# Attention stage, vector engine: per-hazard semaphores in place of drains, and fewer cross-engine waits in take_best, weigh and finish

A Trainium2 kernel in raw Bass, reviewed for correctness before it was run.

## The reference

~~~python
import numpy as np
import jax
import jax.numpy as jnp
def _softmax(x, axis=-1):
    return jax.nn.softmax(x, axis=axis)
def _gelu(x):
    return jax.nn.gelu(x, approximate=True)
def _silu(x):
    return jax.nn.silu(x)
def _sigmoid(x):
    return jax.nn.sigmoid(x)
def _layernorm(x, axis=-1, eps=1e-05):
    m = jnp.mean(x, axis=axis, keepdims=True)
    v = jnp.var(x, axis=axis, keepdims=True)
    return (x - m) / jnp.sqrt(v + eps)
def _scatter_add(tgt, idx, src, axis=0):
    return tgt.at[idx].add(src)
def _segment_sum(src, seg, n):
    return jax.ops.segment_sum(src, seg, n)
kernel_name = 'mk_gnn_resnorm_d4_gnn_r8_872fdf'
def setup_inputs(seed: int=0):
    np.random.seed(seed)
    _w = jnp.asarray
    def _rec_inputs():
        import jax
        import jax.numpy as jnp
        _gk = jax.random.key(seed)
        x = -7.329e-05 + 0.9999 * jax.random.normal(jax.random.fold_in(_gk, 1), (1250, 1024), jnp.float32)
        _s = jax.random.randint(jax.random.fold_in(_gk, 2), (10000,), 0, 1250, jnp.int32)
        _d = jax.random.randint(jax.random.fold_in(_gk, 3), (10000,), 0, 1250, jnp.int32)
        _loop = jnp.arange(1250, dtype=jnp.int32)
        src = jnp.concatenate([_s, _d, _loop])
        dst = jnp.concatenate([_d, _s, _loop])
        _o = jnp.argsort(dst, stable=True)
        src = src[_o]
        dst = dst[_o]
        edge_weight = -0.000130211 + 0.031236 * jax.random.normal(jax.random.fold_in(_gk, 13), (21250,), jnp.float32)
        return (x, src, dst, edge_weight)
    x, src, dst, edge_weight = _rec_inputs()
    def _L0_gnn_setup():
        import jax, jax.numpy as jnp
        import numpy as np
        INDIM = 1024
        OUTDIM = 1024
        NNZ = 8192
        N = 6250
        key = jax.random.key(seed)
        k1, k2, k3, k4, k5 = jax.random.split(key, 5)
        x = jax.random.normal(k1, (N, INDIM), dtype=jnp.float32)
        stdv = np.sqrt(6.0 / (INDIM + OUTDIM))
        nnz_weight = jax.random.uniform(k2, (NNZ,), dtype=jnp.float32, minval=-stdv, maxval=stdv)
        bias = jax.random.normal(k3, (OUTDIM,), dtype=jnp.float32) * 0.02
        row = jax.random.randint(k4, (NNZ,), 0, OUTDIM, dtype=jnp.int64)
        col = jax.random.randint(k5, (NNZ,), 0, INDIM, dtype=jnp.int64)
        edge_index = jnp.stack([row, col])
        return {'x': x, 'nnz_weight': nnz_weight, 'bias': bias, 'edge_index': edge_index}
    _L0_gnn_all = _L0_gnn_setup()
    _L0_gnn_in = {k: v for k, v in _L0_gnn_all.items() if k in ('bias',)}
    del _L0_gnn_all
    def _L1_gnn_setup():
        import jax, jax.numpy as jnp
        import numpy as np
        N = 2500
        E = 40000
        IN = 1024
        HID = 256
        H = 4
        D = HID // H
        OUT = 1024
        EPS = 1e-06
        NEG_SLOPE = 0.2
        key = jax.random.key(seed)
        ks = jax.random.split(key, 8)
        x = jax.random.normal(ks[0], (N, IN), dtype=jnp.float32)
        edge_index = jax.random.randint(ks[1], (2, E), 0, N, dtype=jnp.int64)
        s = 0.02
        return {'x': x, 'edge_index': edge_index, 'rms_w': jnp.ones((IN,), dtype=jnp.float32), 'W_down': jax.random.normal(ks[2], (IN, HID), dtype=jnp.float32) * s, 'Wl': jax.random.normal(ks[3], (HID, HID), dtype=jnp.float32) * s, 'Wr': jax.random.normal(ks[4], (HID, HID), dtype=jnp.float32) * s, 'att': jax.random.normal(ks[5], (H, D), dtype=jnp.float32) * s, 'W_up': jax.random.normal(ks[6], (HID, OUT), dtype=jnp.float32) * s}
    _L1_gnn_all = _L1_gnn_setup()
    _L1_gnn_in = {k: v for k, v in _L1_gnn_all.items() if k in ('rms_w', 'W_down', 'Wl', 'Wr', 'att', 'W_up')}
    del _L1_gnn_all
    def _L2_gnn_setup():
        import jax, jax.numpy as jnp
        import numpy as np
        N_NODES = 1250
        N_EDGES = 20000
        DIM = 1024
        key = jax.random.key(seed)
        k1, k2, k3 = jax.random.split(key, 3)
        x = jax.random.normal(k1, (N_NODES, DIM), dtype=jnp.float32)
        edge_index = jax.random.randint(k2, (2, N_EDGES), 0, N_NODES, dtype=jnp.int64)
        W = jax.random.normal(k3, (DIM, DIM), dtype=jnp.float32) * (1.0 / np.sqrt(DIM))
        b = jnp.zeros((DIM,), dtype=jnp.float32)
        return {'x': x, 'edge_index': edge_index, 'W': W, 'b': b}
    _L2_gnn_all = _L2_gnn_setup()
    _L2_gnn_in = {k: v for k, v in _L2_gnn_all.items() if k in ('W', 'b')}
    del _L2_gnn_all
    def _L3_gnn_setup():
        import jax, jax.numpy as jnp
        import numpy as np
        N_NODES = 3125
        N_EDGES = 50000
        D = 1024
        def _sage_layer(h, edge_src, edge_dst, deg_inv, W_self, W_neigh, b):
            msg = h[edge_src]
            agg = jax.ops.segment_sum(msg, edge_dst, num_segments=h.shape[0])
            mean = agg * deg_inv[:, None]
            return h @ W_self + mean @ W_neigh + b
        key = jax.random.key(seed)
        ks = jax.random.split(key, 8)
        s = 1.0 / np.sqrt(D)
        return {'x': jax.random.normal(ks[0], (N_NODES, D), dtype=jnp.float32), 'edge_src': jax.random.randint(ks[1], (N_EDGES,), 0, N_NODES, dtype=jnp.int32), 'edge_dst': jax.random.randint(ks[2], (N_EDGES,), 0, N_NODES, dtype=jnp.int32), 'W_self0': jax.random.normal(ks[3], (D, D), dtype=jnp.float32) * s, 'W_neigh0': jax.random.normal(ks[4], (D, D), dtype=jnp.float32) * s, 'b0': jnp.zeros((D,), dtype=jnp.float32), 'W_self1': jax.random.normal(ks[5], (D, D), dtype=jnp.float32) * s, 'W_neigh1': jax.random.normal(ks[6], (D, D), dtype=jnp.float32) * s, 'b1': jnp.zeros((D,), dtype=jnp.float32)}
    _L3_gnn_all = _L3_gnn_setup()
    _L3_gnn_in = {k: v for k, v in _L3_gnn_all.items() if k in ('W_self0', 'W_neigh0', 'b0', 'W_self1', 'W_neigh1', 'b1')}
    del _L3_gnn_all
    return {'x': x, 'src': src, 'dst': dst, 'edge_weight': edge_weight, 'L0_gnn_bias': _L0_gnn_in['bias'], 'L1_gnn_rms_w': _L1_gnn_in['rms_w'], 'L1_gnn_W_down': _L1_gnn_in['W_down'], 'L1_gnn_Wl': _L1_gnn_in['Wl'], 'L1_gnn_Wr': _L1_gnn_in['Wr'], 'L1_gnn_att': _L1_gnn_in['att'], 'L1_gnn_W_up': _L1_gnn_in['W_up'], 'L2_gnn_W': _L2_gnn_in['W'], 'L2_gnn_b': _L2_gnn_in['b'], 'L3_gnn_W_self0': _L3_gnn_in['W_self0'], 'L3_gnn_W_neigh0': _L3_gnn_in['W_neigh0'], 'L3_gnn_b0': _L3_gnn_in['b0'], 'L3_gnn_W_self1': _L3_gnn_in['W_self1'], 'L3_gnn_W_neigh1': _L3_gnn_in['W_neigh1'], 'L3_gnn_b1': _L3_gnn_in['b1']}
def reference(x, src, dst, edge_weight, L0_gnn_bias, L1_gnn_rms_w, L1_gnn_W_down, L1_gnn_Wl, L1_gnn_Wr, L1_gnn_att, L1_gnn_W_up, L2_gnn_W, L2_gnn_b, L3_gnn_W_self0, L3_gnn_W_neigh0, L3_gnn_b0, L3_gnn_W_self1, L3_gnn_W_neigh1, L3_gnn_b1):
    import jax
    import jax.numpy as jnp
    def _L0_gnn_ref(x, nnz_weight, bias, edge_index):
        import jax, jax.numpy as jnp
        import numpy as np
        INDIM = 1024
        OUTDIM = 1024
        NNZ = 8192
        N = 6250
        row, col = (edge_index[0], edge_index[1])
        W = jnp.zeros((OUTDIM, INDIM), dtype=nnz_weight.dtype).at[row, col].add(nnz_weight)
        return x @ W.T + bias
    def _L1_gnn_ref(x, edge_index, rms_w, W_down, Wl, Wr, att, W_up):
        import jax, jax.numpy as jnp
        import numpy as np
        N = 2500
        E = 40000
        IN = 1024
        HID = 256
        H = 4
        D = HID // H
        OUT = 1024
        EPS = 1e-06
        NEG_SLOPE = 0.2
        n = x.shape[0]
        ms = jnp.mean(jnp.square(x), axis=-1, keepdims=True)
        x = x * jax.lax.rsqrt(ms + EPS) * rms_w
        x = x @ W_down
        loop = jnp.arange(n, dtype=edge_index.dtype)
        src = jnp.concatenate([edge_index[0], loop])
        dst = jnp.concatenate([edge_index[1], loop])
        xl = (x @ Wl).reshape(n, H, D)
        xr = (x @ Wr).reshape(n, H, D)
        msg = xl[src] + xr[dst]
        act = jnp.where(msg > 0, msg, NEG_SLOPE * msg)
        e = jnp.einsum('ehd,hd->eh', act, att)
        m = jax.ops.segment_max(e, dst, num_segments=n)
        p = jnp.exp(e - m[dst])
        denom = jax.ops.segment_sum(p, dst, num_segments=n)
        alpha = p / (denom[dst] + 1e-16)
        out = jax.ops.segment_sum(alpha[..., None] * xl[src], dst, num_segments=n)
        out = out.reshape(n, HID)
        return out @ W_up
    def _L2_gnn_ref(x, edge_index, W, b):
        import jax, jax.numpy as jnp
        import numpy as np
        N_NODES = 1250
        N_EDGES = 20000
        DIM = 1024
        n = x.shape[0]
        loops = jnp.arange(n, dtype=edge_index.dtype)
        src = jnp.concatenate([edge_index[0], loops])
        dst = jnp.concatenate([edge_index[1], loops])
        deg = jax.ops.segment_sum(jnp.ones_like(dst, dtype=x.dtype), dst, num_segments=n)
        dinv = jnp.where(deg > 0, jax.lax.rsqrt(deg), jnp.zeros_like(deg))
        norm = dinv[src] * dinv[dst]
        h = x @ W
        msg = h[src] * norm[:, None]
        out = jax.ops.segment_sum(msg, dst, num_segments=n) + b
        return jax.nn.relu(out)
    def _L3_gnn_ref(x, edge_src, edge_dst, W_self0, W_neigh0, b0, W_self1, W_neigh1, b1):
        import jax, jax.numpy as jnp
        import numpy as np
        N_NODES = 3125
        N_EDGES = 50000
        D = 1024
        def _sage_layer(h, edge_src, edge_dst, deg_inv, W_self, W_neigh, b):
            msg = h[edge_src]
            agg = jax.ops.segment_sum(msg, edge_dst, num_segments=h.shape[0])
            mean = agg * deg_inv[:, None]
            return h @ W_self + mean @ W_neigh + b
        N = x.shape[0]
        deg = jax.ops.segment_sum(jnp.ones_like(edge_dst, dtype=x.dtype), edge_dst, num_segments=N)
        deg_inv = 1.0 / jnp.maximum(deg, 1.0)
        h = jax.nn.relu(_sage_layer(x, edge_src, edge_dst, deg_inv, W_self0, W_neigh0, b0))
        out = _sage_layer(h, edge_src, edge_dst, deg_inv, W_self1, W_neigh1, b1)
        return out
    edge_index = jnp.stack([src, dst])
    x = _layernorm(x + _L0_gnn_ref(x, edge_weight, L0_gnn_bias, edge_index), axis=-1)
    x = _layernorm(x + _L1_gnn_ref(x, edge_index, L1_gnn_rms_w, L1_gnn_W_down, L1_gnn_Wl, L1_gnn_Wr, L1_gnn_att, L1_gnn_W_up), axis=-1)
    x = _layernorm(x + _L2_gnn_ref(x, edge_index, L2_gnn_W, L2_gnn_b), axis=-1)
    x = _layernorm(x + _L3_gnn_ref(x, src, dst, L3_gnn_W_self0, L3_gnn_W_neigh0, L3_gnn_b0, L3_gnn_W_self1, L3_gnn_W_neigh1, L3_gnn_b1), axis=-1)
    return x
_drawn_inputs = setup_inputs
def setup_inputs(seed=0):
    import zlib
    import numpy as np
    out = dict(_drawn_inputs(seed))
    spreads = {'L1_gnn_rms_w': (1.0, 0.6),
     'L2_gnn_b': (0.0, 0.1),
     'L3_gnn_b0': (0.0, 0.1),
     'L3_gnn_b1': (0.0, 0.1)}
    factors = {'L1_gnn_W_down': 3.25,
     'L1_gnn_Wl': 3.272,
     'L1_gnn_Wr': 8.0,
     'L1_gnn_att': 8.0,
     'L1_gnn_W_up': 3.268}
    for name, (base, spread) in spreads.items():
        noise = np.random.default_rng([zlib.crc32(name.encode()), seed]).standard_normal(out[name].shape)
        drawn = base * np.exp(spread * noise) if base else spread * noise
        out[name] = jnp.asarray(drawn.astype(out[name].dtype))
    for name, factor in factors.items():
        out[name] = (out[name] * factor).astype(out[name].dtype)
    return out
~~~

## The kernel before

This version passed the check below.

Parts that the change does not touch are left out, as marked.

~~~python
from contextlib import ExitStack
import concourse.bass as bass
from concourse import mybir
DT = mybir.dt
F32, F32R, I32 = DT.float32, DT.float32r, DT.int32
ALU = mybir.AluOpType
ACT = mybir.ActivationFunctionType
AX = mybir.AxisListType
P = 128
NODES, EDGES = 1250, 21250
FEAT, HID, HEADS = 1024, 256, 4
HEAD_DIM = HID // HEADS
BLOCKS = -(-NODES // P)
ROWS = BLOCKS * P
KB = FEAT // P
HALF = 512
PART = P // 2
QUAD = HALF // P
PAIR = 2 * P
SUB = 55
SUBS = -(-NODES // SUB)
SUB_TILES = 8
WINDOW = SUB_TILES * P
GROUP = 32
ROW_GROUPS = 6
FINE = 8
ROW_FINES = GROUP // FINE * ROW_GROUPS
ROW_EDGES = GROUP * ROW_GROUPS
ROUNDS = -(-P * ROW_EDGES // WINDOW)
EDGES_HELD = (ROUNDS + 1) * WINDOW + P * ROW_EDGES
CELL = 11
CELL_VIEW = 2 * P
CELL_COLS = CELL * BLOCKS
BATCH = 4
BATCHES = -(-NODES // (CELL * BATCH))
CELLS = BATCH * BATCHES
WEIGHT_BATCHES = -(-FEAT // (CELL * BATCH))
CELL_ROUNDS = -(-P * ROW_EDGES // CELL_VIEW)
FIELDS = 3
KH = HID // P
QUADS = SUB_TILES // QUAD
FAR_EDGE = 32768.0
NO_NODE = 4 * ROWS
EPS = 1e-5
RMS_EPS = 1e-6
SLOPE = 0.2
BOUND = 40.0
BIG_ROOT = 2.0 ** 50
class Memory:
    def __init__(self, nc, ctx, stage):
        self.nc, self.ctx, self.stage, self.named, self.gathered = nc, ctx, stage, [], []
    def sb(self, name, shape, dtype=F32, side=None):
        return self.ctx.enter_context(self.nc.sbuf_tensor(f"{self.stage}_{name}", shape, dtype, side=side))
    def ps(self, name, shape):
        return self.ctx.enter_context(self.nc.psum_tensor(f"{self.stage}_{name}", shape, F32))
    def sem(self, name):
        self.named.append(self.ctx.enter_context(self.nc.semaphore(f"{self.stage}_{name}")))
# ... lines 58 to 72 left out
def setup(nc, io, g, edge_fields):
    with ExitStack() as ctx:
# ... lines 75 to 136 left out
        def _(dve):
# ... lines 138 to 182 left out
            for n in range(2):
                nc.vector.tensor_reduce(found[n][:, 0:CELLS], cell_hit[:, n], AX.X, ALU.max).then_inc(found_ready, 1)
            nc.vector.tensor_reduce(fine_spans[:, 0, :], dst_held[:, :, :], AX.X, ALU.min)
            nc.vector.tensor_reduce(fine_spans[:, 1, :], dst_held[:, :, :], AX.X, ALU.max)
# ... lines 187 to 200 left out
            nc.vector.tensor_reduce(found[2][:, 0:2 * SUBS], sub_hit[:, :, :, :].rearrange("p t s g -> p (t s) g"),
                                    AX.X, ALU.max).then_inc(found_ready, 1)
            dve.wait_ge(found_turned, 3)
            nc.vector.tensor_reduce(most[2][:, :], found_t[2][:, :], AX.X, ALU.max).then_inc(most_ready, 1)
            nc.vector.tensor_copy(g["ident_r"][:, :], g["ident"][:, :])
            nc.vector.tensor_copy(g["node"][:, :], node_i[:, :])
# ... lines 207 to 268 left out
def build_graph(nc, g, edge_fields, wt_d, w_hi, w_lo, xt_first, xt_d):
    COUNT_LAG, FILL = 1, 8
# ... lines 271 to 274 left out
    with nc.Fori(0, rounds), ExitStack() as ctx:
# ... lines 276 to 336 left out
        def _(dve):
# ... lines 338 to 342 left out
            nc.vector.tensor_scalar(fields[:, :, 1], fields[:, :, 1], P - 1, None, ALU.bitwise_and)
            nc.vector.tensor_tensor(key, key, src_high[:, :], ALU.add).then_inc(key_made, 1)
            dve.drain()
            nc.vector.tensor_copy(part, fields[:, :, 1]).then_inc(part_made, 1)
# ... lines 347 to 366 left out
            def add_counts(b):
# ... lines 368 to 370 left out
                nc.vector.tensor_tensor(held, count_ps[b % 2][:, :].rearrange("p (n a) -> p a n", a=BLOCKS),
                                        held.bitcast(F32), ALU.add).then_inc(added, 1)
            def add_weights(b):
                held = g["weights_held"][0:CELL_COLS, b, :]
                dve.wait_ge(cells_done, b + 1)
                nc.vector.tensor_tensor(held, weight_ps[b % 2][:, :], held, ALU.add).then_inc(weight_out, 1)
            for b in range(BATCHES):
                make_hot(b)
# ... lines 379 to 484 left out
class WeightSplit:
    def __init__(self, m, name, dram, width, blocks=KB, scale=None):
        self.dram, self.width, self.blocks, self.scale = dram, width, blocks, scale
        self.slots = blocks
# ... lines 489 to 494 left out
    def load(self, sp):
        for k in range(self.blocks):
            if k >= self.slots:
                sp.wait_ge(self.raw_free, k - self.slots + 1)
            sp.dma_start(self.raw[:, k % self.slots, :], self.dram[k * P:(k + 1) * P, :])\
                .then_inc(self.raw_ready[k % self.slots], 16)
    def high(self, act, nc, blocks=None):
        for k in blocks or range(self.blocks):
            act.wait_ge(self.raw_ready[k % self.slots], 16 * (k // self.slots + 1))
# ... lines 504 to 513 left out
    def wait(self, pe, k):
        pe.wait_ge(self.raw_free, k + 1)
def product(nc, out, hi, lo, split, width=FEAT):
    step = min(width, HALF)
    for k in range(split.blocks):
        split.wait(nc.tensor, k)
        for t, (x, w) in enumerate(((hi, split.hi), (hi, split.lo), (lo, split.hi))):
            for a in range(0, width, step):
# ... lines 522 to 545 left out
def front_stage(nc, g, io, w_hi, w_lo, xt_first, x1_d, xl_d, xr_d, loop_d, best, summed, first_src, dst_wide):
    EARLY, CLEAR, LAST_FILL = BLOCKS - 3, 4, 48
    LAST_ROW, OWN_ROWS = (BLOCKS - 1) * P, 56
    with ExitStack() as ctx:
# ... lines 550 to 586 left out
        def own_messages(engine, first, end, heads):
            for h in heads:
                own_xl = bass.AP(xl_d.tensor, first * SUB * HID + h * HEAD_DIM,
                                 [[HID, OWN_ROWS], [SUB * HID, end - first], [1, HEAD_DIM]])
                engine.dma_start(summed[0:OWN_ROWS, first:end, h, 0:HEAD_DIM], own_xl).then_inc(g["own_loaded"], 16)
        def own_scores(engine, first, end, nodes=PART):
            for t in range(2):
# ... lines 594 to 677 left out
        def _(pe):
            def multiply(tile, half):
                u = tile % 2
                passes = [(part, k) for part in range(3) for k in range(KB)]
# ... lines 682 to 805 left out
        def _(dve):
# ... lines 807 to 813 left out
            def add_bias(tile):
                u = tile % 2
                dve.wait_ge(x_ready[u], 16 * (tile // 2 + 1))
                nc.vector.tensor_tensor(x[:, u, :], x[:, u, :], bias[:, :], ALU.add).then_inc(s["bias_added"], 1)
            def finish(tile):
                u = tile % 2
# ... lines 820 to 824 left out
                dve.wait_ge(s["multiplied"], tile + 1)
                nc.vector.tensor_tensor(y[:, u, :], y_ps[:, :], x[:, u, :], ALU.add).then_inc(s["y_ps_free"], 1)
                dve.drain()
                norm.program(dve, nc, y[:, u, :], y[:, u, :], tile + 1).then_inc(s["normed"], 1)
            def scale_down(tile):
# ... lines 830 to 834 left out
                if tile >= 1:
                    dve.wait_ge(s["down_turned"], tile)
                nc.vector.tensor_scalar(down[:, :], down_ps[:, :], rms[:, u, 1:2], None, ALU.mult)\
                    .then_inc(s["down_ready"], 1)
            def take_turned(tile):
# ... lines 840 to 848 left out
            def take_heads(tile):
# ... lines 850 to 853 left out
                dve.wait_ge(s["xl_ready"], tile + 1)
                nc.vector.tensor_tensor(loop_sum[:, :], xr_ps[:, :], xl[:, u, :], ALU.add)\
                    .then_inc(s["xr_ready"], 1)
                dve.drain()
                nc.vector.scalar_tensor_tensor(out=loop_sum[:, :], in0=loop_sum[:, :], scalar=SLOPE,
                                               in1=loop_sum[:, :], op0=ALU.mult, op1=ALU.max)
                dve.drain()
                nc.vector.tensor_tensor(loop_sum[:, :], loop_sum[:, :], att_row[:, :], ALU.mult)
                dve.drain()
                nc.vector.tensor_reduce(loop_score[:, u, :].rearrange("p (t k) -> p k t", t=2),
                                        loop_sum[:, :].rearrange("p (k t d) -> p k t d", k=KH, t=2),
                                        AX.X, ALU.add).then_inc(s["xr_whole"], 1)
            split_x(0)
            for k in range(KB):
# ... lines 868 to 872 left out
            for tile in range(BLOCKS + 2):
# ... lines 874 to 881 left out
                if tile == 0:
                    for split in (w, left, right):
                        split.low(dve, nc)
                    dve.wait_ge(s["att_ready"], 16)
                    add_bias(1)
# ... lines 887 to 897 left out
def attention_stage(nc, g, src_d, dst_d, xl_d, xr_d, best, summed, x1_d, mixed_d, fetched, first_src, dst_wide):
    UNITS = QUADS * KH
    LAST = SUBS * UNITS
    FIRST_FILL, LAST_FILL = 32, 24
    RAWS = len(fetched.raw)
    FETCH_VISITS, SPLIT_VISITS = (4, 4, 5, 5, 6, 9, 12, 15, 18, 21), (5, 6, 8, 9, 11, 12, 14, 15, 17, 18)
    STORE_LAG, AHEAD_VISIT, AHEAD_NEEDS = 5, 17, -(-len(fetched.mixed) * P // SUB)
    rounds = nc.values_load(g["rounds"][0:1, 1:2], min_val=1, max_val=ROUNDS)
    with nc.Fori(0, rounds) as again, ExitStack() as ctx:
        m = Memory(nc, ctx, "attention")
        def slots(name, shape, dtype=F32, n=2):
            return [m.sb(f"{name}{s}", shape, dtype) for s in range(n)]
        src = [first_src] + slots("src", [P, SUB_TILES], I32)
        dst = slots("dst", [P, SUB_TILES], I32, 4)
        wide = [dst_wide, m.sb("dst_wide1", [P, WINDOW], I32)]
        xr = slots("xr", [P, HID], F32R, 3)
        got = slots("got", [P, SUB_TILES, HID], F32, 3)
        hot_t = slots("hot_t", [P, WINDOW], F32R, 3)
        scaled = slots("scaled", [P, HALF])
        bent = slots("bent", [P, HALF], F32, 3)
        far = slots("far", [P, WINDOW], F32, 3)
        score_rows = m.sb("score_rows", [P, HALF], F32R)
        apart = slots("apart", [P, HALF], F32, QUADS)
        unit_max = slots("unit_max", [P, QUADS, KH])
        new_best = slots("new_best", [P, KH], F32R)
        fall = slots("fall", [P, KH])
        shift = slots("shift", [P, P + 2 * HEADS], F32R)
        shifted_rows = m.sb("shifted_rows", [P, HALF])
        clamped = m.sb("clamped", [P, QUAD, QUADS * HEADS])
        keep = slots("keep", [SUB, HEADS])
        hot = slots("hot", [P, SUB_TILES + 1, SUB])
        weighted = slots("weighted", [P, SUB_TILES, HEADS, HEAD_DIM + 1])
        inverse = m.sb("inverse", [SUB, HEADS])
        mixed = slots("mixed", [SUB, HID])
        nothing = m.sb("nothing", [ROWS - SUB * SUBS, HEAD_DIM])
        message_ps = [m.ps(f"message_ps{s}", [P, HALF]) for s in range(2)]
        spread_ps = [m.ps(f"spread_ps{s}", [P, HALF]) for s in range(2)]
        row_ps = [m.ps(f"row_ps{s}", [P, HALF]) for s in range(2)]
        mix_ps = [m.ps(f"mix_ps{s}", [P, HALF]) for s in range(2)]
        cleared, nothing_made, nothing_stored = (m.sem(n) for n in "cleared nothing_made nothing_stored".split())
        src_ready, dst_ready, xr_ready, raw_ready = (
            m.sems(f"{n}_ready", k) for n, k in (("src", 3), ("dst", 4), ("xr", 3), ("raw", RAWS)))
        w_high_ready, w_low_ready, next_loaded, ahead_loaded = (
            m.sem(n) for n in "w_high_ready w_low_ready next_loaded ahead_loaded".split())
        wide_ready = m.sems("wide_ready")
        got_ready = [m.sems(f"got_ready{s}_", QUADS) for s in range(3)]
        m.gathered = [sem for slot in got_ready for sem in slot]
        hot_t_ready, message_ready, scaled_ready, bent_ready, scored, rows_ready, far_ready, spread_out, maxed = (
            m.sem(n) for n in
            "hot_t_ready message_ready scaled_ready bent_ready scored rows_ready far_ready spread_out maxed".split())
        fall_ready, shift_ready, shifted, shifted_out, turned, clamp_ready, exp_ready, keep_ready, hot_ready = (
            m.sem(n) for n in
            "fall_ready shift_ready shifted shifted_out turned clamp_ready exp_ready keep_ready hot_ready".split())
        weighed, mixed_in, out_ready = (m.sem(n) for n in "weighed mixed_in out_ready".split())
        mixed_stored = m.sems("mixed_stored")
        block = m.block(gpsimd_works=True)
        def half_of(u):
            return u % QUADS, u // QUADS
        def pair_of(u):
            a, k = half_of(u)
            return 2 * (a * KH + k), 2 * (a * KH + k) + 2
        @block.sync
        def _(sp):
            def load(j):
                base = sp.value_load(g["edge_first"][0:1, j:j + 1], min_val=0, max_val=P * ROW_EDGES - FINE)
                edge = sp.snap(base + again * WINDOW, min_val=0, max_val=EDGES_HELD - WINDOW)
                window = bass.ds(edge, WINDOW)
                if j >= 3:
                    sp.wait_ge(got_ready[j % 3][QUADS - 1], 16 * QUAD * (j // 3))
                if j >= 1:
                    sp.dma_start(src[j % 3][:, :], src_d[window].rearrange("(p t) -> p t", p=P))\
                        .then_inc(src_ready[j % 3], 16)
                if j >= 2:
                    sp.wait_ge(far_ready, j - 1)
                if j >= 1:
                    sp.dma_start(wide[j % 2][:, :], dst_d[window].partition_broadcast(P)).then_inc(wide_ready[j % 2], 16)
                if j >= 4:
                    sp.wait_ge(hot_ready, j - 3)
                sp.dma_start(dst[j % 4][:, :], dst_d[window].rearrange("(p t) -> p t", p=P))\
                    .then_inc(dst_ready[j % 4], 16)
                if j >= 3:
                    sp.wait_ge(shifted, j - 2)
                else:
                    sp.wait_ge(cleared, j + 1)
                held = min(PART, 32 * ((ROWS - j * SUB) // 32))
                for part in range(2):
                    sp.dma_start(xr[j % 3][part * PART:part * PART + held, :].bitcast(F32),
                                 xr_d[part][j * SUB:j * SUB + held, :]).then_inc(xr_ready[j % 3], 16)
            def fetch(k):
                if k >= RAWS:
                    sp.wait_ge(w_low_ready, 2 * (k - RAWS + 1))
                sp.dma_start(fetched.raw[k % RAWS][:, :], fetched.rows[k]).then_inc(raw_ready[k % RAWS], 16)
            def load_next():
                base = sp.value_load(g["edge_first"][0:1, 0:1], min_val=0, max_val=P * ROW_EDGES - FINE)
                edge = sp.snap(base + again * WINDOW + WINDOW, min_val=0, max_val=EDGES_HELD - WINDOW)
                window = bass.ds(edge, WINDOW)
                last = SUBS - 1 - (SUBS - 1) % 3
                sp.wait_ge(got_ready[0][QUADS - 1], 16 * QUAD * (last // 3 + 1))
                sp.dma_start(src[0][:, :], src_d[window].rearrange("(p t) -> p t", p=P)).then_inc(next_loaded, 16)
                sp.wait_ge(far_ready, SUBS)
# ... lines 998 to 1013 left out
            for h in range(HEADS):
                sp.dma_start(mixed_d[SUB * SUBS:ROWS, h * HEAD_DIM:(h + 1) * HEAD_DIM], nothing[:, :])\
                    .then_inc(nothing_stored, 16)
            for j in range(3, SUBS):
# ... lines 1018 to 1036 left out
        def _(pool):
            for j in range(SUBS):
# ... lines 1039 to 1041 left out
                for t in range(SUB_TILES):
                    if j >= 3 and t % QUAD == 0:
                        pool.wait_ge(weighed, QUADS * (j - 3) + 1 + t // QUAD)
                    pool.indirect_dma_start(got[s][:, t, :], None, xl_d,
                                            bass.IndirectOffsetOnAxis(src[s][:, t:t + 1], 0))\
                        .then_inc(got_ready[s][t // QUAD], 16)
        @block.tensor
        def _(pe):
            def messages(i):
                j, a, k, b = i // UNITS, i % UNITS // KH, i % KH, i % 2
                s = j % 3
                if i == 0:
                    pe.wait_ge(cleared, 1)
                if i % UNITS == 0:
                    pe.wait_ge(xr_ready[s], 32 * (j // 3 + 1))
                    pe.wait_ge(hot_t_ready, j + 1)
# ... lines 1058 to 1068 left out
            def score(i):
                j, a, k = i // UNITS, i % UNITS // KH, i % KH
                pe.wait_ge(bent_ready, i + 1)
                nc.tensor.matmul(row_ps[j % 2][:, :], g["att_rows"][:, k, (1 - a) * HEADS:(1 - a) * HEADS + P],
                                 bent[i % 3][:, :], start=(i % UNITS == 0), stop=(i % UNITS == UNITS - 1),
                                 skip_group_check=True).then_inc(scored, 1)
            def spread(j, u):
# ... lines 1076 to 1078 left out
                elif i >= 2:
                    pe.wait_ge(maxed, i - 1)
                nc.tensor.matmul(spread_ps[u % 2][:, :], picked(g, *pair_of(u)), score_rows[:, :],
                                 start=True, stop=True).then_inc(spread_out, 1)
# ... lines 1083 to 1096 left out
            def mix(j, tiles):
                for t in tiles:
                    if t % QUAD == 0:
                        pe.wait_ge(weighed, QUADS * j + t // QUAD + 1)
                    last = nc.tensor.matmul(mix_ps[j % 2][0:2 * SUB, 0:HEADS * (HEAD_DIM + 1)],
                                            hot[j % 2][:, t:t + 2, :].rearrange("p t n -> p (t n)"),
                                            weighted[j % 2][:, t].rearrange("p h d -> p (h d)"), start=(t == 0),
                                            stop=(t == SUB_TILES - 1))
                    if t == SUB_TILES - 1:
                        last.then_inc(mixed_in, 1)
            def fill(n):
                for _ in range(n):
                    nc.tensor.matmul(mix_ps[1][:, 0:PAIR], picked(g, 0, 2), picked(g, 0, 4), start=True, stop=True)
            fill(FIRST_FILL)
            for i in range(LAST + 2 * UNITS):
                j, q = i // UNITS, i % UNITS
                if i < LAST:
                    messages(i)
# ... lines 1115 to 1141 left out
        def _(act):
# ... lines 1143 to 1157 left out
            def take_rows(j):
                act.wait_ge(scored, (j + 1) * UNITS)
                nc.scalar.activation(score_rows[:, :], row_ps[j % 2][:, :], ACT.Copy).then_inc(rows_ready, 1)
            def keep_sums(j):
                b = j % 2
                held = keep[b][:, :].rearrange("p (k t) -> p t k", t=2)
                for part in range(2):
                    last = nc.scalar.activation(held[:, part, :], fall[b][part * PART:part * PART + SUB, :], ACT.Exp)
                last.then_inc(keep_ready, 1)
            def take_shifted(j):
                act.wait_ge(shifted, j + 1)
                nc.scalar.activation(shifted_rows[:, :], row_ps[j % 2][:, :], ACT.Copy).then_inc(shifted_out, 1)
            def exponentials(j):
                act.wait_ge(clamp_ready, j + 1)
                nc.scalar.activation(
                    weighted[j % 2][:, :, :, HEAD_DIM].rearrange("p (a t) h -> p t a h", t=QUAD),
                    clamped[:, :, :].rearrange("p t (a h) -> p t a h", a=QUADS), ACT.Exp).then_inc(exp_ready, 1)
            def high(n):
                k, columns = n // 2, slice(n % 2 * HALF, (n % 2 + 1) * HALF)
                act.wait_ge(raw_ready[k % RAWS], 16 * (k // RAWS + 1))
                nc.scalar.activation(fetched.hi[k][:, columns], fetched.raw[k % RAWS][:, columns], ACT.Copy)\
                    .then_inc(w_high_ready, 1)
            mark_far(0)
            find_nodes(0)
            for i in range(LAST + 2 * UNITS):
                j, q = i // UNITS, i % UNITS
                if q == 0 and 2 <= j <= SUBS + 1:
                    exponentials(j - 2)
                if i < LAST:
                    scale(i)
                if q == 0 and 2 <= j <= SUBS + 1:
                    keep_sums(j - 2)
                if q == 0 and j in SPLIT_VISITS:
                    high(SPLIT_VISITS.index(j))
                if q == 1 and 1 <= j <= SUBS:
                    take_rows(j - 1)
                if q == (0 if j == 0 else 2) and j + 1 < SUBS:
                    mark_far(j + 1)
                if q == (0 if j == 0 else 3) and j + 1 < SUBS:
                    find_nodes(j + 1)
                if q == 3 and 1 <= j <= SUBS:
                    take_shifted(j - 1)
        @block.vector
        def _(dve):
            def clear(s):
                nc.vector.memset(xr[s][:, :].bitcast(F32), 0.0).then_inc(cleared, 1)
            def bend(i):
                dve.wait_ge(scaled_ready, i + 1)
                nc.vector.tensor_tensor(bent[i % 3][:, :], message_ps[i % 2][:, :], scaled[i % 2][:, :], ALU.max)\
                    .then_inc(bent_ready, 1)
            def take_max(j, u):
                a, k = half_of(u)
                held = far[j % 3][:, a * HALF:(a + 1) * HALF]
                dve.wait_ge(spread_out, j * UNITS + u + 1)
                nc.vector.tensor_tensor_reduce(apart[a][:, :] if k == 0 else held, spread_ps[u % 2][:, :], held,
                                               1.0, best[:, j, k:k + 1], ALU.subtract, ALU.max, unit_max[j % 2][:, a, k:k + 1])\
                    .then_inc(maxed, 1)
            def take_best(j):
                b = j % 2
                dve.drain()
                nc.vector.tensor_tensor(new_best[b][:, :], unit_max[b][:, 0, :], unit_max[b][:, 1, :], ALU.max)
                dve.drain()
                now = new_best[b][:, :].bitcast(F32)
                nc.vector.tensor_tensor(shift[b][:, HEADS:2 * HEADS].rearrange("p (k t) -> p k t", t=2),
                                        now.unsqueeze(2).to_broadcast([P, KH, 2]),
                                        g["part_sign"][:, :].unsqueeze(1).to_broadcast([P, KH, 2]), ALU.mult)\
                    .then_inc(shift_ready, 1)
                nc.vector.tensor_tensor(fall[b][:, :], best[:, j, :], now, ALU.subtract).then_inc(fall_ready, 1)
            def keep_best(j):
                dve.wait_ge(fall_ready, j + 1)
                nc.vector.tensor_copy(best[:, j, :], new_best[j % 2][:, :].bitcast(F32))
            def find_edges(j):
                dve.wait_ge(dst_ready[j % 4], 16 * (j // 4 + 1))
                shape = [P, SUB_TILES, SUB]
                nc.vector.tensor_tensor(hot[j % 2][:, 0:SUB_TILES, :], g["iota"][:, j * SUB:(j + 1) * SUB].unsqueeze(1)
                                        .to_broadcast(shape), dst[j % 4][:, :].unsqueeze(2).to_broadcast(shape),
                                        ALU.is_equal).then_inc(hot_ready, 1)
            def clamp(j):
                dve.wait_ge(turned, j + 1)
                nc.vector.tensor_scalar(clamped[:, :, :], row_ps[j % 2][:, :].rearrange("p (t r) -> p t r", r=P)
                                        [:, :, 0:QUADS * HEADS], BOUND, None, ALU.min).then_inc(clamp_ready, 1)
            def weigh(j, half):
                b, tiles = j % 2, slice(half * QUAD, (half + 1) * QUAD)
                dve.wait_ge(exp_ready, j + 1)
                dve.wait_ge(hot_ready, j + 1)
                nc.vector.tensor_tensor(weighted[b][:, tiles, :, 0:HEAD_DIM].rearrange("p t h d -> p (t h) d"),
                                        got[j % 3][:, tiles, :].rearrange("p t (h d) -> p (t h) d", h=HEADS),
                                        weighted[b][:, tiles, :, HEAD_DIM:].rearrange("p t h d -> p (t h) d")
                                        .to_broadcast([P, QUAD * HEADS, HEAD_DIM]), ALU.mult)\
                    .then_inc(weighed, 1)
            def finish(j):
                b = j % 2
                whole = summed[0:SUB, j]
                dve.wait_ge(keep_ready, j + 1)
                nc.vector.tensor_tensor(whole, whole, keep[b][:, :].unsqueeze(2)
                                        .to_broadcast([SUB, HEADS, HEAD_DIM + 1]), ALU.mult)
                dve.drain()
                dve.wait_ge(mixed_in, j + 1)
                nc.vector.tensor_tensor(whole, mix_ps[b][0:SUB, 0:HEADS * (HEAD_DIM + 1)]
                                        .rearrange("p (h d) -> p h d", h=HEADS), whole, ALU.add)
                dve.drain()
                nc.vector.tensor_scalar(inverse[:, :], whole[:, :, HEAD_DIM], 1e-16, None, ALU.add)
                dve.drain()
                nc.vector.reciprocal(inverse[:, :], inverse[:, :])
                dve.drain()
                if j >= 2:
                    dve.wait_ge(mixed_stored[b], 16 * (j // 2))
                nc.vector.tensor_tensor(mixed[b][:, :].rearrange("p (h d) -> p h d", h=HEADS), whole[:, :, 0:HEAD_DIM],
                                        inverse[:, :].unsqueeze(2).to_broadcast([SUB, HEADS, HEAD_DIM]), ALU.mult)\
                    .then_inc(out_ready, 1)
            def low(n):
                k, columns = n // 2, slice(n % 2 * HALF, (n % 2 + 1) * HALF)
                dve.wait_ge(w_high_ready, n + 1)
                nc.vector.tensor_tensor(fetched.lo[k][:, columns], fetched.raw[k % RAWS][:, columns],
                                        fetched.hi[k][:, columns].bitcast(F32), ALU.subtract).then_inc(w_low_ready, 1)
            for s in range(3):
                clear(s)
            for s in range(2):
                nc.vector.memset(hot[s][:, SUB_TILES, :], 0.0)
                nc.vector.memset(shift[s][:, :].bitcast(F32), 0.0)
            dve.drain()
            nc.vector.memset(nothing[:, :], 0.0).then_inc(nothing_made, 1)
            dve.wait_ge(g["own_loaded"], 16 * (2 * HEADS + 3 * 2))
            for i in range(LAST + 3 * UNITS):
                j, q = i // UNITS, i % UNITS
                if q == 0 and 2 <= j <= SUBS + 1:
                    clamp(j - 2)
                    weigh(j - 2, 0)
                    weigh(j - 2, 1)
                if q == 2 and 1 <= j <= SUBS:
                    take_max(j - 1, 0)
                    take_max(j - 1, 1)
                if q == 3 and 1 <= j <= SUBS:
                    take_max(j - 1, 3)
                    take_best(j - 1)
                if i < LAST:
                    bend(i)
                if q == 2 and 1 <= j <= SUBS:
                    take_max(j - 1, 2)
                if q == 3 and 1 <= j <= SUBS:
                    find_edges(j - 1)
                    keep_best(j - 1)
                if q == 3 and j in SPLIT_VISITS:
                    low(SPLIT_VISITS.index(j))
                if q == 3 and 3 <= j <= SUBS + 2:
                    finish(j - 3)
class Fetched:
    def __init__(self, m, io):
        self.w_hi = [m.sb(f"w_hi{k}", [P, FEAT], F32R, side="right") for k in range(3)]
        self.w_lo = [m.sb(f"w_lo{k}", [P, FEAT], F32R, side="right") for k in range(3)]
# ... lines 1308 to 1315 left out
GCN, GCN_SUM, SELF, NEIGH, HIDDEN_SUM, SELF_NEXT, NEIGH_NEXT, LAST_SUM = range(8)
def layers_stage(nc, g, io, mixed_d, x1_d, x2_d, x3_d, self_d, hidden_d, out_d, fetched):
    DENSE, SUMS, TURNED = (GCN, SELF, NEIGH, SELF_NEXT, NEIGH_NEXT), (GCN_SUM, HIDDEN_SUM, LAST_SUM), (SELF, SELF_NEXT)
    PHASES, LAST = 8, BLOCKS - 1
    MIXED_SLOTS, UP_SLOTS, UP_AHEAD, MIXED_AHEAD = len(fetched.mixed), 3, 2, 3
    SPLIT, RAWS = len(fetched.w_hi), len(fetched.raw)
    WEIGHTS = {SELF: io["L3_gnn_W_self0"], NEIGH: io["L3_gnn_W_neigh0"], SELF_NEXT: io["L3_gnn_W_self1"],
               NEIGH_NEXT: io["L3_gnn_W_neigh1"]}
    STORED = {GCN: x2_d, GCN_SUM: x3_d, SELF: self_d, HIDDEN_SUM: hidden_d, SELF_NEXT: self_d, LAST_SUM: out_d}
    NORMED = (GCN, GCN_SUM, LAST_SUM)
    BIASES = {GCN_SUM: io["L2_gnn_b"], SELF: io["L3_gnn_b0"], SELF_NEXT: io["L3_gnn_b1"]}
    EVEN, ODD = range(0, BLOCKS, 2), range(1, BLOCKS, 2)
    SIDE_LOADS = ([(GCN_SUM, 0), (SELF, 0)] + [(HIDDEN_SUM, t) for t in EVEN] + [(SELF_NEXT, 0)]
                  + [(LAST_SUM, t) for t in EVEN])
    REST_LOADS = ([(GCN_SUM, t) for t in range(BLOCKS)] + [(HIDDEN_SUM, t) for t in ODD]
# ... lines 1331 to 1341 left out
    with ExitStack() as ctx:
# ... lines 1343 to 1365 left out
        side_ready, side_free, rest_ready, rest_free, loop_added, half_summed, half_normed = (
            m.sem(n) for n in "side_ready side_free rest_ready rest_free loop_added half_summed half_normed".split())
        w_high_ready, w_low_ready, w_free, parts_free = (
            m.sem(n) for n in "w_high_ready w_low_ready w_free parts_free".split())
        mixed_turned, mixed_high, mixed_low, up_multiplied, up_free = (
            m.sem(n) for n in "mixed_turned mixed_high mixed_low up_multiplied up_free".split())
        turned, turned_high, turned_low, multiplied, dense_high, y_ps_free, y_ready = (
            m.sem(n) for n in "turned turned_high turned_low multiplied dense_high y_ps_free y_ready".split())
        def up_tile(t):
            return (x[0], x[1], rest)[t % UP_SLOTS][:, :]
# ... lines 1376 to 1499 left out
        def _(pe):
# ... lines 1501 to 1522 left out
            def turn(phase, t):
                n = turn_number(phase, t)
                if phase == GCN:
                    pe.wait_ge(y_ready, output(GCN, t) + 1)
                    pe.wait_ge(mixed_low, min(max(t + UP_AHEAD, MIXED_AHEAD), BLOCKS))
                    rows_in = y[output(GCN, t) % 2]
                else:
# ... lines 1530 to 1689 left out
        def _(dve):
# ... lines 1691 to 1703 left out
            def take_dense(phase, t):
# ... lines 1705 to 1707 left out
                nc.vector.scalar_tensor_tensor(out=lo[t], in0=y_ps[n % 2][:, :], scalar=scale, in1=hi[t].bitcast(F32),
                                               op0=ALU.mult, op1=ALU.subtract).then_inc(y_ps_free, 1)
            def add_loops(t):
                dve.wait_ge(counts_ready[t % 2], 16 * (t // 2 + 1))
                nc.vector.tensor_tensor(counts[t % 2][:, t, :], counts[t % 2][:, t, :].bitcast(F32), g["ident"][:, :],
                                        ALU.add).then_inc(loop_added, 1)
            def output_slot(phase, t):
                o = output(phase, t)
# ... lines 1716 to 1722 left out
            def finish_up(t):
# ... lines 1724 to 1726 left out
                dve.wait_ge(up_multiplied, t + 1)
                nc.vector.tensor_tensor(out, up_ps[:, :], up_tile(t), ALU.add).then_inc(up_free, 1)
                dve.drain()
                normalise(GCN, t, out)
            def finish_gcn(t):
# ... lines 1732 to 1736 left out
                nc.vector.scalar_tensor_tensor(out=out, in0=y_ps[n % 2][:, :], scalar=g["root"][:, t:t + 1],
                                               in1=side[:, :], op0=ALU.mult, op1=ALU.add).then_inc(y_ps_free, 1)
                dve.drain()
                if t == LAST:
                    dve.sem_inc(side_free, 1)
                nc.vector.scalar_tensor_tensor(out=out, in0=out, scalar=0.0, in1=rest[:, :], op0=ALU.max,
                                               op1=ALU.add).then_inc(rest_free, 1)
                dve.drain()
                normalise(GCN_SUM, t, out)
            def finish_self(phase, t):
# ... lines 1747 to 1749 left out
                dve.wait_ge(multiplied, n + 1)
                nc.vector.tensor_tensor(out, y_ps[n % 2][:, :], side[:, :], ALU.add).then_inc(y_ps_free, 1)
                dve.drain()
                if t == LAST:
                    dve.sem_inc(side_free, 1)
                if phase == SELF_NEXT:
                    dve.wait_ge(rest_ready, 16 * (REST_LOADS.index((phase, t)) + 1))
                    nc.vector.tensor_tensor(out, out, rest[:, :], ALU.add).then_inc(rest_free, 1)
                    dve.drain()
                dve.sem_inc(y_ready, 1)
            def finish_sum(phase, t):
# ... lines 1761 to 1769 left out
                nc.vector.scalar_tensor_tensor(out=out, in0=y_ps[n % 2][:, :], scalar=g["inverse"][:, t:t + 1],
                                               in1=own[:, :], op0=ALU.mult, op1=ALU.add).then_inc(y_ps_free, 1)
                dve.drain()
                dve.sem_inc(rest_free if t % 2 else side_free, 1)
                if phase == HIDDEN_SUM:
                    nc.vector.tensor_scalar(out, out, 0.0, None, ALU.max).then_inc(y_ready, 1)
                else:
                    normalise(phase, t, out)
            def finish_last():
# ... lines 1779 to 1794 left out
                for h in range(2):
                    columns = slice(h * HALF, (h + 1) * HALF)
                    nc.vector.tensor_scalar(out[:, columns], out[:, columns], norm.mean_var[:, 0:1], norm.rstd[:, :],
                                            ALU.subtract, ALU.mult).then_inc(half_normed, 1)
            take_mixed(0)
            take_mixed(1)
# ... lines 1801 to 1842 left out
def graph_layers(nc, io, out):
    def dram(name, shape):
        return nc.dram_tensor(name, shape, F32, kind="Internal").ap()
# ... lines 1846 to 1905 left out
def kernel(**inputs):
# ... lines 1907 to 1934 left out
    io = {n: nc.dram_tensor(f"in_{n}", a.shape, mybir.dt.from_np(a.dtype), kind="ExternalInput").ap()
          for n, a in arrays.items()}
    out = nc.dram_tensor("out", (ROWS, FEAT), F32, kind="ExternalOutput").ap()
# ... lines 1938 to 1941 left out
~~~

## The change

The attention loop's vector program used full drains in `take_best` and `finish` to order dependent pairs of vector instructions. The change gives each such pair its own semaphore (`best_found`, `lowered`, `summed_up`, `guarded`, `inverted`), or reuses `maxed`, so that only the producing instruction is waited for. It also removes waits on `hot_ready`, `keep_ready` and `mixed_in`, and the second wait on `exp_ready`, on the view that other waits in the pipelined loop already imply them. The aim is less stall and issue time per sub-block, with the same arithmetic.

~~~diff
--- before.py
+++ after.py
@@ -948,8 +948,10 @@
         fall_ready, shift_ready, shifted, shifted_out, turned, clamp_ready, exp_ready, keep_ready, hot_ready = (
             m.sem(n) for n in
             "fall_ready shift_ready shifted shifted_out turned clamp_ready exp_ready keep_ready hot_ready".split())
         weighed, mixed_in, out_ready = (m.sem(n) for n in "weighed mixed_in out_ready".split())
+        best_found, lowered, summed_up, guarded, inverted = (
+            m.sem(n) for n in "best_found lowered summed_up guarded inverted".split())
         mixed_stored = m.sems("mixed_stored")
         block = m.block(gpsimd_works=True)
         def half_of(u):
             return u % QUADS, u // QUADS
@@ -1213,11 +1215,12 @@
                                                1.0, best[:, j, k:k + 1], ALU.subtract, ALU.max, unit_max[j % 2][:, a, k:k + 1])\
                     .then_inc(maxed, 1)
             def take_best(j):
                 b = j % 2
-                dve.drain()
-                nc.vector.tensor_tensor(new_best[b][:, :], unit_max[b][:, 0, :], unit_max[b][:, 1, :], ALU.max)
-                dve.drain()
+                dve.wait_ge(maxed, (j + 1) * UNITS)
+                nc.vector.tensor_tensor(new_best[b][:, :], unit_max[b][:, 0, :], unit_max[b][:, 1, :], ALU.max)\
+                    .then_inc(best_found, 1)
+                dve.wait_ge(best_found, j + 1)
                 now = new_best[b][:, :].bitcast(F32)
                 nc.vector.tensor_tensor(shift[b][:, HEADS:2 * HEADS].rearrange("p (k t) -> p k t", t=2),
                                         now.unsqueeze(2).to_broadcast([P, KH, 2]),
                                         g["part_sign"][:, :].unsqueeze(1).to_broadcast([P, KH, 2]), ALU.mult)\
@@ -1237,30 +1240,28 @@
                 nc.vector.tensor_scalar(clamped[:, :, :], row_ps[j % 2][:, :].rearrange("p (t r) -> p t r", r=P)
                                         [:, :, 0:QUADS * HEADS], BOUND, None, ALU.min).then_inc(clamp_ready, 1)
             def weigh(j, half):
                 b, tiles = j % 2, slice(half * QUAD, (half + 1) * QUAD)
-                dve.wait_ge(exp_ready, j + 1)
-                dve.wait_ge(hot_ready, j + 1)
+                if half == 0:
+                    dve.wait_ge(exp_ready, j + 1)
                 nc.vector.tensor_tensor(weighted[b][:, tiles, :, 0:HEAD_DIM].rearrange("p t h d -> p (t h) d"),
                                         got[j % 3][:, tiles, :].rearrange("p t (h d) -> p (t h) d", h=HEADS),
                                         weighted[b][:, tiles, :, HEAD_DIM:].rearrange("p t h d -> p (t h) d")
                                         .to_broadcast([P, QUAD * HEADS, HEAD_DIM]), ALU.mult)\
                     .then_inc(weighed, 1)
             def finish(j):
                 b = j % 2
                 whole = summed[0:SUB, j]
-                dve.wait_ge(keep_ready, j + 1)
                 nc.vector.tensor_tensor(whole, whole, keep[b][:, :].unsqueeze(2)
-                                        .to_broadcast([SUB, HEADS, HEAD_DIM + 1]), ALU.mult)
-                dve.drain()
-                dve.wait_ge(mixed_in, j + 1)
+                                        .to_broadcast([SUB, HEADS, HEAD_DIM + 1]), ALU.mult).then_inc(lowered, 1)
+                dve.wait_ge(lowered, j + 1)
                 nc.vector.tensor_tensor(whole, mix_ps[b][0:SUB, 0:HEADS * (HEAD_DIM + 1)]
-                                        .rearrange("p (h d) -> p h d", h=HEADS), whole, ALU.add)
-                dve.drain()
-                nc.vector.tensor_scalar(inverse[:, :], whole[:, :, HEAD_DIM], 1e-16, None, ALU.add)
-                dve.drain()
-                nc.vector.reciprocal(inverse[:, :], inverse[:, :])
-                dve.drain()
+                                        .rearrange("p (h d) -> p h d", h=HEADS), whole, ALU.add).then_inc(summed_up, 1)
+                dve.wait_ge(summed_up, j + 1)
+                nc.vector.tensor_scalar(inverse[:, :], whole[:, :, HEAD_DIM], 1e-16, None, ALU.add).then_inc(guarded, 1)
+                dve.wait_ge(guarded, j + 1)
+                nc.vector.reciprocal(inverse[:, :], inverse[:, :]).then_inc(inverted, 1)
+                dve.wait_ge(inverted, j + 1)
                 if j >= 2:
                     dve.wait_ge(mixed_stored[b], 16 * (j // 2))
                 nc.vector.tensor_tensor(mixed[b][:, :].rearrange("p (h d) -> p h d", h=HEADS), whole[:, :, 0:HEAD_DIM],
                                         inverse[:, :].unsqueeze(2).to_broadcast([SUB, HEADS, HEAD_DIM]), ALU.mult)\
~~~

## The check

The check is the build for the chip, then a run in the instruction-level simulator with its race detector on. The run must end, and the outputs must be finite and agree with the reference within bounds. The ways it can end:

A. it passes
B. a data race: two accesses to the same memory (SBUF, PSUM or DRAM) that nothing orders, a PSUM bank conflict among them
C. a semaphore race: a wait that different increments can meet, or an increment or clear that is not ordered with a wait and can change what the wait sees
D. deadlock or hang: instructions wait on each other for ever, whether the build finds the cycle, the simulator stops, or the run times out
E. NaN or inf turns up in an output or on the way
F. wrong values: finite, but they differ from the reference by more than the check allows
G. a read of memory that was never written or still holds another tile's data, or an access out of bounds
H. the build refuses the kernel: no space, an operand or instruction that the hardware rules do not allow, or a check of the builder such as low-precision accumulation
I. the chip stops the program with an error

## The review, before the run

Constants: `SUBS` = ceil(1250/55) = 23, `QUADS` = 2, `KH` = 2, `UNITS` = 4 and `LAST` = 92. A visit is `i // UNITS`. The vector loop runs visits 0 to 25. The tensor and scalar loops run visits 0 to 24.

**New same-engine chains.**
- `take_best(j)` waits for `maxed >= 4(j+1)`. By then `take_max(j, 0..3)` have been issued, units 0 to 2 in q 2 and unit 3 just before the call. The count is reachable and exact.
- `best_found`, `lowered`, `summed_up`, `guarded` and `inverted` each rise once per j and are awaited at j+1. Vector increments and vector waits only, so no ambiguity and no deadlock.
- Every read-after-write that a drain covered has a wait: `unit_max`, `new_best`, `whole` twice, `inverse` twice.

**`weigh`.** The second half follows the first on the same engine, so one `exp_ready` wait is enough. `hot_ready` matters to PE's `mix`. `find_edges(j)` is earlier in the vector queue than `weigh(j)`, so `weighed` implies it. The old code relied on in-order completion in the same way: `keep_sums` increments only on its second activation.

**Reuse of buffers.**
- `weighted[b]` and `hot[b]` are rewritten after `mix(j-2)`. Visit j+1 waits on `spread_out` for j, which PE issues after that mix.
- `mix_ps[b]` is rewritten only after `weighed` of j, which follows `finish(j-2)` on the vector engine.
- `keep[b]` is rewritten after `clamp_ready` of j, which also follows `finish(j-2)`.
- `fall[b]` is covered by `scaled_ready` in `bend`.
- `mixed[b]` keeps its `mixed_stored` wait.

**`finish` without `keep_ready` and `mixed_in`.** This is the place to trust least. `finish(j)` runs at visit j+3, q 3, and needs `keep_sums(j)` (ACT, visit j+2) and `mix(j)` (PE, visit j+2 at the latest).
- j ≤ 19: `bend(i)` at visit j+3 waits for `scaled_ready`. ACT issues that scale after `keep_sums(j)`, and it depends on a PE message issued after `mix(j)`. Covered.
- j = 20, visit 23: no `bend`. `take_max(22, ...)` waits for `spread_out`, issued after `mix(20)`. `weigh(21, 0)` waits for `exp_ready >= 22`, after `keep_sums(20)`. Covered.
- j = 21, visit 24: `weigh(22, 0)` waits for `exp_ready >= 23`, and `exponentials(22)` follows `keep_sums(21)`. `clamp(22)` waits for `turned >= 23`, which should follow `mix(21)`; that PE loop body is not shown.
- j = 22, visit 25: `clamp` and `weigh` stop at `j <= SUBS + 1` = 24, `take_max` at 23, and `bend` at `i < LAST`. After `weigh(22, 1)` the vector engine runs only `finish(21)` and `finish(22)`. Their waits are on its own semaphores and on `mixed_stored`: store 19 (160 on slot 1), then store 20 (176 on slot 0).

For j = 22 the last ACT event awaited is `exp_ready >= 23`. In ACT's visit 24, `exponentials(22)` comes before `keep_sums(22)`, so the wait does not cover the write of `keep[0]`. The read in `whole * keep[b]` is unordered with it.

PE's `mix(22)` cannot finish until `weighed >= 46`, which the vector engine itself raises. Nothing returns from PE to the vector engine after that, because `mixed_in >= 23` was the only such edge. The read of `mix_ps[0][0:SUB, ...]` is therefore unordered with the eight accumulating matmuls into that bank.

On timing, `finish(21)` and the first multiply of `finish(22)` are a handful of short instructions. At least four fp32 matmuls of 260 columns remain after the second `weighed`. Real overlap is plausible, with a partial sum read or a PSUM bank collision; the Trainium skill's "PSUM — Partial Sum Buffer" says engines must be kept apart by bank and quadrant with a semaphore. A detector that follows semaphore edges flags it whatever the timing.

**Other.** Five more semaphores should fit. Shapes, dtypes and the arithmetic are unchanged. `keep_ready` and `mixed_in` may now have no waiter, which is harmless if the block ends with a barrier.

Chances: A 6%, B 86%, C 2%, D 1%, E 1%, F 3%, G 0.5%, H 0.3%, I 0.2%.

Forecast: B

## The result

The version failed with a data race.

~~~text
PsumBankConflict: PSUM bank conflict (core 0): DVE READ(attention_mix_ps1) and the earlier PE WRITE(attention_mix_ps1) both use PSUM bank 7, partitions 0-31, and nothing orders them: the earlier instruction is PE instruction #2633 and engine DVE is only synchronized with PE instructions through #2632. Two engines may not access one 2048-byte PSUM bank within the same 32-partition quadrant at the same time, reads included and whether or not their bytes overlap (here partitions 0-109 on PE and 0-54 on DVE): the bank is one single-ported RAM per partition and the hardware does not arbitrate. On trn2 the NEFF runs to completion and NRT reports TRAINIUM_NC_ERROR_TYPE_PSUM_COLLISION (NRT_EXEC_COMPLETED_WITH_ERR, code 1004), a colliding read can return corrupted data and a colliding Activation or DVE write is mostly dropped; measured for every pairing of a PE write, an Activation read or write and a DVE read or write in one block, clean across quadrants and across banks. Order the two with a semaphore wait, or put them on different banks. (neuron-cc's scheduler fences such pairs, in a pass concourse does not run; Tile serializes the accesses to each PSUM bank.)
Prior Instruction I-6526 :  PE Matmult out=[dt.float32@attention_mix_ps1_set:[[512, 110], [1, 260]]] in=[dt.float32@attention_weighted1_set+1820:[[2080, 128], [1, 260]], dt.float32@attention_hot1_set+385:[[495, 128], [1, 110]]] start_tensor_calc=False stop_tensor_calc=True tile_size=(128, 128) tile_position=(0, 0)  update:S[attention_mixed_in]++1
Current Instruction I-7976 : DVE TensorTensor wait:S[attention_lowered]>=22 out=[dt.float32@heads_summed_set+5460:[[5980, 55], [1, 260]]] in=[dt.float32@attention_mix_ps1_set:[[512, 55], [1, 260]], dt.float32@heads_summed_set+5460:[[5980, 55], [1, 260]]] op=AluOpType.add  update:S[attention_summed_up]++1
~~~

## The repair

A later version passed the same check. Against the failing version:

~~~diff
--- before.py
+++ after.py
@@ -1245,18 +1245,21 @@
                     dve.wait_ge(exp_ready, j + 1)
                 nc.vector.tensor_tensor(weighted[b][:, tiles, :, 0:HEAD_DIM].rearrange("p t h d -> p (t h) d"),
                                         got[j % 3][:, tiles, :].rearrange("p t (h d) -> p (t h) d", h=HEADS),
                                         weighted[b][:, tiles, :, HEAD_DIM:].rearrange("p t h d -> p (t h) d")
                                         .to_broadcast([P, QUAD * HEADS, HEAD_DIM]), ALU.mult)\
                     .then_inc(weighed, 1)
             def finish(j):
                 b = j % 2
                 whole = summed[0:SUB, j]
+                if j == SUBS - 1:
+                    dve.wait_ge(keep_ready, j + 1)
+                dve.wait_ge(mixed_in, j + 1)
                 nc.vector.tensor_tensor(whole, whole, keep[b][:, :].unsqueeze(2)
                                         .to_broadcast([SUB, HEADS, HEAD_DIM + 1]), ALU.mult).then_inc(lowered, 1)
                 dve.wait_ge(lowered, j + 1)
                 nc.vector.tensor_tensor(whole, mix_ps[b][0:SUB, 0:HEADS * (HEAD_DIM + 1)]
                                         .rearrange("p (h d) -> p h d", h=HEADS), whole, ALU.add).then_inc(summed_up, 1)
                 dve.wait_ge(summed_up, j + 1)
                 nc.vector.tensor_scalar(inverse[:, :], whole[:, :, HEAD_DIM], 1e-16, None, ALU.add).then_inc(guarded, 1)
                 dve.wait_ge(guarded, j + 1)
                 nc.vector.reciprocal(inverse[:, :], inverse[:, :]).then_inc(inverted, 1)
~~~

## Why

The fault is the removal of `dve.wait_ge(mixed_in, j + 1)` from `finish`. On the lines printed, `mixed_in` is the only semaphore that the last matmul of `mix` raises: `if t == SUB_TILES - 1: last.then_inc(mixed_in, 1)`. With that wait gone, the vector engine's read of `mix_ps[b]` is ordered only by whatever other waits happen to cover.

The message gives the trip. The vector instruction waits for `S[attention_lowered]>=22`, and `finish` waits for `lowered` at j + 1, so j = 21 and b = 1. That is `mix_ps1`. The output offset agrees: 5460 = 21 × 260, with 260 = `HEADS * (HEAD_DIM + 1)`.

The PE instruction reads `hot1` at 385 = 7 × 55 and `weighted1` at 1820 = 7 × 260. It is therefore t = 7, the matmul with `stop` that carries the `mixed_in` increment. No later sub-block writes `mix_ps1`, and the reads of earlier odd sub-blocks raised no conflict, so it is `mix(21)`.

The loop's end explains why an implied order stops holding. `finish(j)` runs at q = 3 of visit j + 3.

- For j ≤ 19, `bend(i)` in that visit waits on `scaled_ready` first, which follows a recent PE message.
- For j = 20, visit 23 has no `bend`, but `take_max(22, ...)` still waits on `spread_out`.
- For j = 21, visit 24 has neither. Of the waits that can bring news from PE, only `turned >= 23` in `clamp(22)` and `exp_ready >= 23` in `weigh(22, 0)` remain.

The tool says that the vector engine is synchronized with PE through instruction #2632 and no further. The final matmul of `mix(21)` is #2633, one past that point. The vector read and the PE write therefore share bank 7, partitions 0-31, with nothing between them.

What #2632 is cannot be read from the lines shown. `mix(j, tiles)` takes a list of tiles, so a sub-block's matmuls may be issued in pieces with other PE work between them. Matmuls of `mix` before t = 7 carry no increment, so #2632 is probably other work whose increment the vector engine waits for directly or through ACT. This is an inference.

In the repair, `dve.wait_ge(mixed_in, j + 1)` removes the reported conflict. The increment sits on the last matmul itself, so once it is seen that matmul has completed, with the earlier matmuls of the group before it. This is a real order between the two engines, so it cures the fault. It stands before the first multiply, where the original stood after it; either place precedes the PSUM read.

The other restored line, `dve.wait_ge(keep_ready, j + 1)` under `if j == SUBS - 1`, does not act on this message. It covers j = 22 alone. There, `exponentials(22)` precedes `keep_sums(22)` in ACT's visit 24, so `exp_ready >= 23` says nothing about the write of `keep[0]`. The failing run stopped earlier, so it could not report a race there. For j ≤ 21 the repaired version leaves the `keep_ready` wait out and passes.

The new same-engine semaphores and the thinner waits in `weigh` stay in the repaired version, so they are not the cause. A repair that waits on `mixed_in` only for the last two sub-blocks is not run.

## On a chip

Yes, it could do harm: the tool's text and the Trainium skill's "PSUM — Partial Sum Buffer" both say that a vector read and a PE write in one bank and quadrant at the same time raise a collision error (status 1004) and can return wrong data. A read that came before the last matmul would also miss that tile's contribution. Whether the two would in fact overlap on a chip is not shown.

## The review in hindsight

The letter and the cause were right. The deciding step was listing, for each closing visit, which waits still reach the vector engine once `bend` and `take_max` have stopped, and seeing that `mixed_in` was the edge that had been lost.

The trip was one too late. For j = 21 the review wrote that `turned >= 23` "should follow `mix(21)`; that PE loop body is not shown", and it put the race at j = 22. The tool found it at j = 21, on `mix_ps1`. The lines that would settle that order are left out, and the review said so, but it still treated the trip as the less doubtful one.

A printed line argued for more doubt: `mix(j, tiles)` takes its tiles as a list, so part of the group may be issued after other PE work, and only t = 7 carries an increment. The `keep[0]` race at j = 22 was also named. The run stopped before it, and the repair restores a wait for exactly that trip.

## What to carry to other kernels

When a wait is removed because other waits in a pipelined loop imply it, check each of the last trips separately: the stages that supplied the implied order stop at different visits. List the waits that still run in each closing visit, and confirm that one of them reaches the producer's last instruction, not merely an earlier one on the same engine. For a PSUM group, check that the reader's wait reaches the final matmul itself, since a wait that reaches one PE instruction short of it can still leave a bank conflict.
